# A change to a kernel

A Trainium2 kernel in raw Bass. Each change is traced through the code before it is run; then its result is given, and at the end why.

## The inputs

From the reference program:

~~~python
kernel_name = 'mk_prb_d2_jaxref_r8_79e052'
~~~

The reference program's inputs, by name, type and shape:

~~~text
L0_attn_x: float32 [2, 1024, 256]
L0_attn_A_log: float32 [256, 16]
L0_attn_D_param: float32 [256]
L0_attn_x_proj_w: float32 [160, 256]
L0_attn_dt_proj_w: float32 [256, 128]
L0_attn_dt_proj_b: float32 [256]
L0_ffn_router_w: float32 [8, 256]
L0_ffn_gate_w: float32 [8, 176, 256]
L0_ffn_up_w: float32 [8, 176, 256]
L0_ffn_down_w: float32 [8, 256, 176]
L1_attn_wq_sem: float32 [256, 1024]
L1_attn_wk_sem: float32 [256, 1024]
L1_attn_wq_geo: float32 [256, 1024]
L1_attn_wk_geo: float32 [256, 1024]
L1_attn_wv: float32 [256, 2048]
L1_attn_wo: float32 [2048, 256]
L1_attn_gate_logit: float32 [16]
L1_ffn_gate_w: float32 [60, 256]
L1_ffn_shared_gate_w: float32 [1, 256]
L1_ffn_w13: float32 [60, 352, 256]
L1_ffn_w2: float32 [60, 256, 176]
L1_ffn_se_gate_up_w: float32 [1408, 256]
L1_ffn_se_down_w: float32 [256, 704]
~~~

## The kernel

This version passes the check below. Parts that the changes do not touch are left out, as marked.

~~~python
from contextlib import ExitStack
import numpy as np
import concourse.bass as bass
from concourse import mybir
F32 = mybir.dt.float32
F32R = mybir.dt.float32r
BF16 = mybir.dt.bfloat16
I32 = mybir.dt.int32
U32 = mybir.dt.uint32
ALU = mybir.AluOpType
ACT = mybir.ActivationFunctionType
AX = mybir.AxisListType
P = 128
BATCH, SEQ, D = 2, 1024, 256
T = BATCH * SEQ
NT = T // P
DC = D // P
NG = 4
GT = NT // NG
EPS = 1e-5
STATES, RANK = 16, 128
E0, E1 = 8, 60
# ... lines 23 to 36 left out
HEADS, QK = 16, 64
class Route:
    def __init__(self, tiles_n, slots, result, etab_dram, w13_dram, w2_dram, routed, n_weights):
        self.tiles_n, self.routed, self.n_weights = tiles_n, routed, n_weights
# ... lines 41 to 50 left out
def build(nc, x_in, a_log, d_param, xproj, dtproj, dt_bias, w13_0, w2_0,
          router1, w13_1, w2_1, shared13, shared2, wqk, wv_pairs, wo_h, gate_logit, rope, out):
    ctx = ExitStack()
    with ctx:
        def sb(name, shape, dt=F32):
            return ctx.enter_context(nc.sbuf_tensor(name, shape, dt))
        def sem(name):
            return ctx.enter_context(nc.semaphore(name))
        def dram(name, shape, dt=F32):
            return nc.dram_tensor(name, shape, dt).ap()
        ps = ctx.enter_context(nc.psum_tensor("ps", [P, 8, 512], F32))
# ... lines 62 to 71 left out
        ident_b = sb("ident_b", [P, P], BF16)
        before = sb("before", [P, P], BF16)
        ones_b = sb("ones_b", [P, P], BF16)
        zero_b = sb("zero_b", [P, P], BF16)
# ... lines 76 to 83 left out
        def sb0(name, shape, dt=F32):
            return base0.enter_context(nc.sbuf_tensor(name, shape, dt))
# ... lines 86 to 183 left out
        def sbk(name, shape, dt=F32):
            return ctx1.enter_context(nc.sbuf_tensor(name, shape, dt))
        ctx1 = ExitStack()
        xnr = sbk("xnr", [P, DC, T], F32R)
        xnl = sbk("xnl", [P, DC, T], F32R)
        gsc = sbk("gsc", [P, 2, HEADS])
# ... lines 190 to 200 left out
        def sba(name, shape, dt=F32):
            return att.enter_context(nc.sbuf_tensor(name, shape, dt))
# ... lines 203 to 208 left out
        xnT1 = until_heads.enter_context(nc.sbuf_tensor("xnT1", [P, DC, T], F32))
        until_heads.close()
        qkr = sba("qkr", [P, 2, 2, SEQ], F32R)
        qkl = sba("qkl", [P, 2, 2, SEQ], F32R)
        wraw = sba("wraw", [P, 2, DC, P])
        wr = sba("wr", [P, 2, 2, DC, P], F32R)
        wl = sba("wl", [P, 2, 2, DC, P], F32R)
        wvraw = sba("wvraw", [P, DC, 2 * P])
        wvr = sba("wvr", [P, DC, 2 * P], F32R)
        wvl = sba("wvl", [P, DC, 2 * P], F32R)
        woraw = sba("woraw", [P, D])
        wor = sba("wor", [P, 2, D], F32R)
        wol = sba("wol", [P, 2, D], F32R)
        rope_t = sba("rope_t", [P, 2, SEQ])
        otr = sba("otr", [P, 2 * P], F32R)
        otl = sba("otl", [P, 2 * P], F32R)
        sw = sba("sw", [P, 2, 512])
# ... lines 226 to 232 stand in the diff
        pb = sbo("pb", [P, 2, SEQ])
        v = sbo("v", [P, 8, 2 * P])
        pt = [sbo("pt0", [P, 6, 2 * P]), sbo("pt1", [P, 8, 2 * P])]
        R1 = Route(TILES1, sorted1, result1, etab1, w13_1, w2_1, TILES1, E1)
        route_buffers(R1, 1, E1, K1, lambda n, sh, dt=F32: route_early[n] if n in route_early else sbo(n, sh, dt), E1 + 1,
                            lambda n, sh, dt=F32: kept[n], E1 + 1)
        iota_b = sbo("iota_b", [P, E1], BF16)
# ... lines 240 to 245 left out
        def sbm(name, shape, dt=F32):
            return over3.enter_context(nc.sbuf_tensor(name, shape, dt))
        ring_buffers(R1, 1, lambda n, sh, dt=F32: early[n] if n in early else sbm(n, sh, dt))
# ... lines 249 to 259 left out
        s_x = [sem(f"x_loaded{g}") for g in range(NG)]
# ... lines 261 to 265 left out
        s_xn = sem("xn_ready")
# ... lines 267 to 294 left out
        s_mask = sem("mask_made")
        s_par1 = sem("params1_loaded")
        s_gate = sem("gate_step")
        s_gact = sem("gate_exp")
        s_xnT1_ps = sem("xn1T_in_psum")
        s_xnT1 = sem("xn1T_copied")
        s_split = sem("xn1_split")
        s_wraw = sem("head_weights_loaded")
        s_wsc = sem("head_weights_scaled")
        s_ws = sem("head_weights_split")
        s_wor = sem("wo_loaded")
        s_wos = sem("wo_split")
        s_rnd = sem("weights_rounded")
        s_wvraw = sem("value_weights_loaded")
        s_wvr = sem("value_weights_rounded")
        s_wvs = sem("value_weights_split")
# ... lines 311 to 316 stand in the diff
        s_b6 = sem("bank6_filled")
        s_otr = sem("output_rounded")
        s_e6 = sem("bank6_taken")
        s_b7 = sem("bank7_filled")
        s_a7 = sem("bank7_swapped")
        s_e7 = sem("bank7_taken")
        s_t2 = sem("rotated")
        s_cols = sem("slot_columns_copied")
        s_staged = sem("token_tile_staged")
        s_rot = sem("rotation_added")
# ... lines 327 to 330 left out
        s_w1 = sem("weights1_step")
        s_w1a = sem("weights1_exp")
        s_xnr = sem("xn1_rounded")
# ... lines 334 to 339 stand in the diff
        s_shs = sem("shared_weights_split")
        s_shgu = sem("shared_gate_up_ready")
        s_sht = sem("shared_tanh_ready")
# ... lines 343 to 348 left out
        def w(eng, s, value):
            if not isinstance(value, int) or value > 0:
                eng.wait_ge(s, value)
# ... lines 352 to 358 left out
        def route_dve(v, r):
            n = [0]
            def step(ins):
                n[0] += 1
                ins.then_inc(r.step, 1)
                v.wait_ge(r.step, n[0])
# ... lines 365 to 385 left out
            v.tensor_tensor(r.cumx[:], r.cum[:], r.m[:], ALU.subtract).then_inc(r.m_ready, 1)
# ... lines 387 to 393 left out
            half = r.E // 2
# ... lines 395 to 407 left out
        def route_pe(pe, r):
            pe.wait_ge(r.m_ready, 1)
            half = r.E // 2
# ... lines 411 to 593 left out
        def shared_splits(g):
            def first():
                g.wait_ge(s_shw, 32)
            def piece(m):
                if m < 2 * DC * 2:
                    sl = (slice(None), m // 4, slice((m % 4) * 352, (m % 4 + 1) * 352))
                    split_piece(g, m, sh_raw13[sl], sh13[0][sl], sh13[1][sl])
                else:
                    sl = (slice(None), slice((m % 2) * 3, (m % 2) * 3 + 3))
# ... lines 603 to 614 left out
        def shared_down(pe, n):
# ... lines 616 to 619 left out
            for tile in range(4):
                bank, cols = total_bank(block, tile)
# ... lines 622 to 647 left out
        def shared_dve(v):
# ... lines 649 to 660 left out
            def add_block(block):
                v.wait_ge(s_shdn, SHC * (block + 1))
                w(v, R1.added, done[0])
                for tile in range(4):
                    i = 4 * block + tile
                    bank, cols = total_bank(block, tile)
                    v.scalar_tensor_tensor(xr[:, i, :], ps[:, bank, cols], R1.weight[:, i, K1:K1 + 1], xr[:, i, :],
                                           ALU.mult, ALU.add).then_inc(R1.shared_added, 1)
                added_blocks[0] = block + 1
            for n in range(UNITS):
# ... lines 671 to 673 left out
                v.scalar_tensor_tensor(sh_ga[0:rows, n % 2], sh_th[0:rows, n % 2], 1.0, ps[0:rows, gate, :], ALU.add, ALU.mult).then_inc(s_shg, 1)
                v.wait_ge(s_shg, n + 1)
                w(v, s_shhr, n - 1)
                v.scalar_tensor_tensor(sh_h[0:rows, n % 2], sh_ga[0:rows, n % 2], 0.5, ps[0:rows, up, :], ALU.mult, ALU.mult).then_inc(s_shh, 1)
# ... lines 678 to 681 left out
                v.tensor_tensor(sh_hl[0:rows, n % 3], sh_h[0:rows, n % 2], sh_hr[0:rows, n % 3].bitcast(F32), ALU.subtract).then_inc(s_shhl, 1)
# ... lines 683 to 702 left out
        def piece_fill(pair, hh, p):
            return second_fill(pair, p) if hh else first_fill(pair, (Q0, K0, Q1, K1_)[p])
# ... lines 705 to 718 left out
        def first_heads(hp):
            return isinstance(hp, int) and hp == 0
        def last_pair(hp):
            return isinstance(hp, int) and hp == PAIRS_H - 1
        def three(pe, out_ap, a_r, a_l, b_r, b_l, start, stop):
# ... lines 724 to 729 stand in the diff
                if qt == 4:
                    w(pe, s_ql, 4 * it + 4)
                if qt == 8:
                    w(pe, s_ql, 4 * it + 6)
                qn = qt % 8
                bank = 2 * (qt % 2)
                for c in range(0, qn + 1, 4):
                    cols = min(4, qn + 1 - c) * P
# ... lines 738 to 759 stand in the diff
                    t0 = b * SEQ + (2 * m + a) * P
                    o = ps[:, 7, a * 2 * P:(a + 1) * 2 * P]
                    for c in range(DC):
                        last = three(pe, o, xnr[:, c, t0:t0 + P], xnl[:, c, t0:t0 + P], wvr[:, c], wvl[:, c], c == 0, c == DC - 1)
                last.then_inc(s_b7, 1)
# ... lines 765 to 779 left out
            def project_out(it, g, slot):
                pe.wait_ge(s_e6, project_fill(it, g) - 1)
                for a in range(2):
# ... lines 783 to 800 stand in the diff
                next_b = ((c + 1) % 4) // 2
                for qt in range(8):
                    transposes(it, qt)
                    if qt < 6:
                        scores(it, qt + 2, hh)
                    elif not last:
                        scores(it, qt + 2, 1 - hh)
                    if qt % 2 == 0:
                        p, g = qt // 2, qt // 2 - 1
                        if not last:
                            if p == 0 and next_b == 0:
                                pe.wait_ge(s_ws, 2 * hp + c // 3 * 2 + (1 - hh) + 1)
# ... lines 813 to 815 left out
                        elif not first(it):
                            if hh == 1:
                                pe.wait_ge(s_e7, value_fill(pair, 3))
                            output(it - 1, 3, 1 - hh)
                    else:
                        g = qt // 2 - 1
                        if g >= 0:
                            if g == 0 and b == 0:
                                pe.wait_ge(s_wos, 2 * hp + hh + 1)
                            project_out(it, g, hh)
                        elif not first(it):
                            project_out(it - 1, 3, 1 - hh)
                        if hh == 0:
                            m = qt // 2
                            if m == 0 and b == 0:
                                pe.wait_ge(s_wvs, hp + 1)
                            values(m, b, value_fill(pair, m))
# ... lines 833 to 838 stand in the diff
                    act.wait_ge(s_T, CHUNKS * it + ci + 1)
                    g = qt // 2
                    if qt % 2 == 0 and j0 == 0:
                        w(act, s_b6, output_fill(it, g - 2) if g >= 2 else output_fill(it - 1, g + 2))
                    cols = slice((qt % 2) * P, (qt % 2 + 1) * P)
                    act.copy(pt[g % 2][:, j0:j1, cols], ps[:, 4 + ci % 2, 0:(j1 - j0) * P].rearrange("p (j q) -> p j q", q=P)).then_inc(s_pl, 1)
            def exp_tile(it, qt, par):
# ... lines 846 to 849 left out
                    w(act, s_T, CHUNKS * it - (2, 0)[qt])
                qn, par = qt % 8, par if qt < 8 else 1 - par
                cols = (qn + 1) * P
# ... lines 853 to 863 stand in the diff
            def output(it, g):
                act.wait_ge(s_b6, output_fill(it, g))
                act.copy(otr[:], ps[:, 6, 0:2 * P]).then_inc(s_otr, 1)
            def softmax_sums(i):
# ... lines 868 to 880 stand in the diff
            exp_tile(0, 0, 0)
            exp_tile(0, 1, 0)
            def body(hp, c, last):
                it, pair, hh = 4 * hp + c, 2 * hp + c // 2, c % 2
                n0 = 4 * (it + 1)
# ... lines 886 to 890 left out
                for qt in range(8):
                    probs(it, qt)
                    if qt % 2 == 0:
                        p = qt // 2
                        if qt > 0 and not last:
                            rounded(n0 + p - 1, p - 1, 1 - hh)
                        elif qt == 0 and not first(it):
                            rounded(4 * it + 3, 3, hh)
# ... lines 899 to 905 stand in the diff
                            exp_tile(it, qt + 2, hh)
                        if qt != 2:
                            take_output(qt)
                    elif qt < 6 or not last:
# ... lines 910 to 926 stand in the diff
                step(last)
# ... lines 928 to 933 stand in the diff
            step(v.tensor_copy(idx_b[:], r.idx[:, :, 0:K1].rearrange("p i k -> p k i")))
            for k in range(K1):
# ... lines 936 to 941 stand in the diff
            step(v.tensor_tensor_scan(r.cum[:].rearrange("p e i -> p (e i)"), r.keep[:].rearrange("p e i -> p (e i)"),
                                      r.m[:].rearrange("p e i -> p (e i)"), 0.0, ALU.mult, ALU.add))
            v.tensor_tensor(r.cumx[:], r.cum[:], r.m[:], ALU.subtract).then_inc(r.m_ready, 1)
            return done
        def route1_ranks(v, done):
            r = R1
            def step(ins):
                done[0] += 1
                ins.then_inc(r.step, 1)
                v.wait_ge(r.step, done[0])
# ... lines 952 to 958 left out
            half = E1 // 2
# ... lines 960 to 967 left out
            def step(ins):
                done[0] += 1
                ins.then_inc(r.step, 1)
                v.wait_ge(r.step, done[0])
            step(v.tensor_tensor(r.prod[:], r.rank[:], r.hot[:, k], ALU.mult))
            step(v.tensor_reduce(r.slotf[:, k, :], r.prod[:].rearrange("p e i -> p i e"), AX.X, ALU.add))
        def route1_table(v, done):
            r = R1
            def step(ins):
                done[0] += 1
                ins.then_inc(r.step, 1)
                v.wait_ge(r.step, done[0])
            v.tensor_copy(r.slot[:], r.slotf[:]).then_inc(r.slots_ready, 1)
            step(v.tensor_scalar(r.ecmp[:], r.upto[:], iota_p[:, 0:1], None, ALU.is_le))
            step(v.tensor_reduce(r.ecol[:, 0:1], r.ecmp[:], AX.X, ALU.add))
            step(v.tensor_scalar(r.ecol[:, 1:2], r.ecol[:, 0:1], float(E1 - 1), None, ALU.min))
            v.tensor_copy(r.ecoli[:], r.ecol[:, 1:2]).then_inc(r.tiles_known, 1)
        def weights1(v):
            v.wait_ge(s_w1a, NT + 2)
            v.tensor_scalar(R1.weight[:, :, K1], R1.weight[:, :, K1], 1.0, None, ALU.add).then_inc(s_w1, 1)
            v.wait_ge(s_w1, 1)
            v.reciprocal(R1.weight[:, :, K1:6], R1.weight[:, :, K1:6]).then_inc(s_w1, 1)
# ... lines 990 to 1001 stand in the diff
                dve.wait_ge(s_qr, n + 1)
                o = (slice(None), buf, p % 2, slice((p // 2) * 512, (p // 2 + 1) * 512))
                dve.tensor_tensor(qkl[o], t1[:, p % 2, :], qkr[o].bitcast(F32), ALU.subtract).then_inc(s_ql, 1)
            def turned(n, p, bank=7):
                dve.wait_ge(s_a7, n + 1)
                w(dve, s_ql, n - 1)
                dve.tensor_tensor(t1[:, p % 2, :], ps[:, bank, :], rope_t[:, 0, (p // 2) * 512:(p // 2 + 1) * 512], ALU.mult).then_inc(s_e7, 1)
            def values(m, fill):
                dve.wait_ge(s_b7, fill)
                dve.tensor_copy(v[:, 2 * m:2 * m + 2, :].rearrange("p i d -> p (i d)"), ps[:, 7, :]).then_inc(s_e7, 1)
            def output(it, g):
                dve.wait_ge(s_otr, 4 * it + g + 1)
                dve.tensor_tensor(otl[:], ps[:, 6, 0:2 * P], otr[:].bitcast(F32), ALU.subtract).then_inc(s_e6, 1)
            def add_out(it, g, b_out, par):
                dve.wait_ge(s_b6, project_fill(it, g))
                for a in range(2):
                    qn = 2 * g + a
                    i = b_out * 8 + qn
                    last = dve.scalar_tensor_tensor(xr[:, i, :], ps[:, 6, a * D:(a + 1) * D], rinv[:, par, qn:qn + 1], xr[:, i, :], ALU.mult, ALU.add)
                last.then_inc(s_e6, 1)
            def invert(it, g, par):
# ... lines 1023 to 1065 stand in the diff
                prev_b = ((c + 3) % 4) // 2
                n0 = 4 * (it + 1)
                for qt in range(8):
                    if qt < 6 or not last:
                        max_tile(it, qt + 2, hh)
# ... lines 1071 to 1082 left out
                    else:
# ... lines 1084 to 1089 left out
                        if hh == 0:
                            values(qt // 2, value_fill(pair, qt // 2))
                    if first_heads(hp) and c < 2 and qt in (3, 7):
                        route1_slots(dve, routed, 2 * c + qt // 4)
                    if first_heads(hp) and c == 1 and qt == 7:
                        route1_table(dve, routed)
                    if first_heads(hp) and c == 2 and qt == 1:
# ... lines 1097 to 1115 stand in the diff
        def att_pool(g):
            def rotate(it, p, fill):
                n = 4 * it + p
                g.wait_ge(s_a7, n + 1)
                g.tensor_tensor(sw[64:128, p % 2, :], sw[64:128, p % 2, :], rope_t[64:128, 1, (p // 2) * 512:(p // 2 + 1) * 512], ALU.mult).then_inc(s_t2, 1)
                g.wait_ge(s_t2, n + 1)
                g.wait_ge(s_e7, fill)
                g.tensor_tensor(t1[64:128, p % 2, :], t1[64:128, p % 2, :], sw[64:128, p % 2, :], ALU.add).then_inc(s_rot, 1)
            g.wait_ge(s_par1, 64)
            for p in range(4):
                rotate(0, p, p + 1)
            def scatter(tile, part, before):
                g.tensor_tensor(fence[:], iota_p[:], iota_p[:], ALU.add).then_inc(s_cols, 1)
                g.tensor_copy(slot_cols[:].unsqueeze(2), R1.slot[:, 2 * part:2 * part + 2, bass.ds(tile, 1)]).then_inc(s_cols, 1)
                if part == 0:
                    g.tensor_copy(staged[:], xn[:, bass.ds(tile, 1), :].rearrange("p o d -> p (o d)")).then_inc(s_staged, 1)
                    g.wait_ge(s_staged, tile + 1)
                g.wait_ge(s_cols, 3 * before + 2)
                g.tensor_tensor(fence[:], iota_p[:], iota_p[:], ALU.add).then_inc(s_cols, 1)
                for k in range(2):
                    g.indirect_dma_start(R1.slots, bass.IndirectOffsetOnAxis(ap=slot_cols[:, k:k + 1], axis=0),
                                         staged[:], None).then_inc(R1.scattered, 16)
                g.wait_ge(R1.scattered, 32 * before + 32)
                g.wait_ge(s_cols, 3 * before + 3)
            def body(hp, c, last):
                it = 4 * hp + c
                g.wait_ge(s_rot, 4 * it + 4)
                if not first_heads(hp):
                    scatter(2 * hp + c // 2, c % 2, it)
                elif c >= 2:
# ... lines 1146 to 1155 stand in the diff
            def load_qk(h):
                w(sp, s_ws, h)
                sp.dma_start(wraw[:], wqk[bass.ds(h, 1)].rearrange("o p a c n -> (o p) a c n")).then_inc(s_wraw, 16)
            def load_values(hp):
                w(sp, s_wvs, hp)
                sp.dma_start(wvraw[:], wv_pairs[bass.ds(hp, 1)].rearrange("o p c n -> (o p) c n")).then_inc(s_wvraw, 16)
            def load_wo(h):
                w(sp, s_wos, h)
                sp.dma_start(woraw[:], wo_h[bass.ds(h, 1)].rearrange("o p n -> (o p) n")).then_inc(s_wor, 16)
# ... lines 1165 to 1177 left out
        def _(sp):
            for g in range(NG):
                sp.dma_start(xr[:, g * GT:(g + 1) * GT, :],
                             x_in[g * GT * P:(g + 1) * GT * P, :].rearrange("(i p) d -> p i d", p=P)).then_inc(s_x[g], 16)
            sp.wait_ge(s_const, 1)
            zero_fill(sp, R0)
            sp.wait_ge(s_bcc, NG)
# ... lines 1185 to 1187 left out
            def c_row(b, j):
                for q in range(2):
                    it = 2 * j + q
                    w(sp, s_hc, 2 * it - 2)
                    sp.dma_start(crow[:, q, :], c_rows[bass.ds(it - b * STATES, 1), b * SEQ:(b + 1) * SEQ]
                                 .to_broadcast([P, SEQ])).then_inc(s_crow[q], 16)
# ... lines 1194 to 1199 left out
            sp.dma_start(rw1[:], router1).then_inc(s_par1, 16)
            sp.dma_start(rope_t[:], rope).then_inc(s_par1, 16)
            sp.dma_start(gsc[:, 0, :], gate_logit.to_broadcast([P, HEADS])).then_inc(s_par1, 16)
            sp.dma_start(gsc[:, 1, :], gate_logit.to_broadcast([P, HEADS])).then_inc(s_par1, 16)
# ... lines 1204 to 1214 left out
            for q in range(NG):
                sp.wait_ge(R1.shared_added, (q + 1) * GT)
                sp.wait_ge(R1.added, (q + 1) * GT * K1)
                sp.dma_start(out[q * GT * P:(q + 1) * GT * P, :].rearrange("(i p) d -> p i d", p=P),
                             xr[:, q * GT:(q + 1) * GT, :]).then_inc(s_out, 16)
            sp.wait_ge(s_out, 16 * NG)
            for q in range(RING):
                sp.wait_ge(R1.stored[q], 16 * R1.routed // RING + R1.stored_before)
# ... lines 1223 to 1225 left out
        def _(g):
            n = [0]
            def step(ins):
                n[0] += 1
                ins.then_inc(s_const, 1)
                g.wait_ge(s_const, n[0])
# ... lines 1232 to 1245 left out
            for q in range(NG):
                g.wait_ge(s_var, q + 1)
                g.tensor_tensor(stat[:, 1, q * GT:(q + 1) * GT], stat[:, 0, q * GT:(q + 1) * GT],
                                neg_half[:, q * GT:(q + 1) * GT], ALU.pow).then_inc(s_rstd, 1)
            route_pool(g, R0)
            def weigh(b, j):
                for q in range(2):
                    it = 2 * j + q
                    g.wait_ge(s_crow[q], 16 * (j + 1))
                    for c in range(DC):
                        g.wait_ge(s_scan, 2 * it + c + 1)
                        w(g, s_ysum, 2 * it + c - 3)
                        g.tensor_tensor(hc[:, q, c], state[:, q, c], crow[:, q], ALU.mult).then_inc(s_hc, 1)
# ... lines 1259 to 1261 left out
            gather_pool(g, R0, range(GT))
            for q in range(NG):
                if q < NG - 1:
                    gather_pool(g, R0, range((q + 1) * GT, (q + 2) * GT))
# ... lines 1266 to 1278 stand in the diff
            gather_pool(g, R1, range(NT))
        N_CONST = 10
        @block.vector
        def _(v):
            def ln(layer):
                def statistics(q):
                    sl = slice(q * GT, (q + 1) * GT)
                    n = 2 * (layer * NG + q)
                    if layer == 0:
                        v.wait_ge(s_x[q], 16)
                    else:
                        gather_dve(v, R0, range(q * GT, (q + 1) * GT))
                        v.wait_ge(R0.added, GT * (q + 1))
                    for i in range(q * GT, (q + 1) * GT):
                        last = v.bn_stats(bn[:, i, :], xr[:, i, :])
                    last.then_inc(s_ln, 1)
                    v.wait_ge(s_ln, n + 1)
                    for i in range(q * GT, (q + 1) * GT):
                        last = v.bn_aggr(mean_var[:, i, :], bn[:, i, :])
                    last.then_inc(s_ln, 1)
                    v.wait_ge(s_ln, n + 2)
                    v.tensor_scalar(stat[:, 0, sl], mean_var[:, sl, 1], EPS, None, ALU.add).then_inc(s_var, 1)
                def normalise(q):
                    v.wait_ge(s_rstd, layer * NG + q + 1)
                    for i in range(q * GT, (q + 1) * GT):
                        last = v.tensor_scalar(xn[:, i, :], xr[:, i, :], mean_var[:, i, 0:1], stat[:, 1, i:i + 1], ALU.subtract, ALU.mult)
                    last.then_inc(s_xn, 1)
                for q in range(NG):
# ... lines 1307 to 1312 stand in the diff
            for q in range(NG):
                v.wait_ge(s_xb, q + 1)
                v.tensor_copy(bcT[:, q * 512:(q + 1) * 512], ps[0:BCR, 6 + q % 2, :]).then_inc(s_bcc, 1)
# ... lines 1316 to 1322 left out
            v.tensor_tensor(R0.weight[:, :, 0], R0.top[:, :, 1], R0.top[:, :, 0], ALU.subtract).then_inc(s_w0, 1)
            for p in range(BATCH * DC):
# ... lines 1325 to 1327 left out
                for k in range(4):
                    v.wait_ge(s_spa, 5 * p + 2 + k)
                    w(v, s_sp, 4 * p + k)
                    v.scalar_tensor_tensor(quads[k], quads[k], FLOORS[k], quads[k - 1] if k else ex, ALU.add, ALU.mult).then_inc(s_sp, 1)
                v.wait_ge(s_sp, 4 * p + 4)
                v.scalar_tensor_tensor(delta[:, c, cols], quads[3], LEAD, pos, ALU.mult, ALU.add).then_inc(s_delta, 1)
                if c == DC - 1:
                    for n in range(b * (TB // 2), (b + 1) * (TB // 2)):
                        v.wait_ge(s_dlT, n + 1)
                        v.tensor_tensor(dxT[:, 2 * n:2 * n + 2, :], ps[:, 6 + n % 2, :].rearrange("p (a d) -> p a d", a=2),
                                        xn[:, 2 * n:2 * n + 2, :], ALU.mult).then_inc(s_dxT, 1)
            v.wait_ge(s_w0, 2)
            v.tensor_scalar(R0.weight[:, :, 0], R0.weight[:, :, 1], 1.0, None, ALU.add).then_inc(s_w0, 1)
# ... lines 1341 to 1343 left out
            def scan(it, q, c):
# ... lines 1345 to 1347 left out
                v.tensor_tensor_scan(state[:, q, c], decay[:, q, c],
                                     ps[:, 4 + 2 * c:6 + 2 * c, :].rearrange("p a t -> p (a t)"), 0.0,
                                     ALU.mult, ALU.add).then_inc(s_scan, 1)
            def last_block(b, it, q):
                w(v, s_dbx, 2 * it - 2)
                v.tensor_scalar(dbxT[:, q, TB - 1, :], dxT[:, b * TB + TB - 1, :], b_col[:, b * TB + TB - 1, bass.ds(it - b * STATES, 1)],
                                None, ALU.mult).then_inc(s_dbxL, 1)
# ... lines 1355 to 1363 left out
            def take_sums(b):
                for c in range(DC):
                    v.wait_ge(s_ysum, 2 * (b + 1) * STATES + c - 1)
                    v.scalar_tensor_tensor(delta[:, c, b * SEQ:(b + 1) * SEQ], xnT[:, c, b * SEQ:(b + 1) * SEQ],
                                           dpar[:, c:c + 1], ps[:, 2 * c:2 * c + 2, :].rearrange("p a t -> p (a t)"),
                                           ALU.mult, ALU.add).then_inc(s_yT, 1)
# ... lines 1370 to 1380 left out
            for i in range(NT // 2):
                v.wait_ge(s_yT_ps, i + 1)
                v.tensor_tensor(xr[:, 2 * i:2 * i + 2, :], xr[:, 2 * i:2 * i + 2, :],
                                ps[:, i % 2, :].rearrange("p (a d) -> p a d", a=2), ALU.add).then_inc(s_yadd, 1)
# ... lines 1385 to 1391 stand in the diff
                ins.then_inc(s_gate, 1)
                v.wait_ge(s_gate, gs[0])
            v.wait_ge(s_gact, 1)
            gstep(v.tensor_scalar(gsc[:], gsc[:], 1.0, None, ALU.add))
# ... lines 1396 to 1401 stand in the diff
            experts_dve(v, R1)
            shared_dve(v)
        @block.scalar
        def _(act):
# ... lines 1406 to 1411 left out
            act.activation(alog[:], alog[:], ACT.Exp).then_inc(s_aneg, 1)
            act.wait_ge(s_aneg, 1)
            act.mul(aneg[:], alog[:], -1.0).then_inc(s_aneg, 1)
            for q in range(NG + 1):
# ... lines 1416 to 1420 left out
                if q:
                    act.wait_ge(s_xd, q)
                    act.copy(dtT[:, (q - 1) * 512:q * 512], ps[:, 4 + (q - 1) % 2, :]).then_inc(s_xdc, 1)
            act.wait_ge(s_const, N_CONST + 4)
            for p in range(BATCH * DC):
# ... lines 1426 to 1433 left out
                act.activation(ex, ex, ACT.Exp, scale=-1.0).then_inc(s_spa, 1)
# ... lines 1435 to 1439 left out
            act.activation(R0.weight[:, :, 1], R0.weight[:, :, 0], ACT.Exp).then_inc(s_w0, 1)
            act.wait_ge(s_aneg, 2)
            act.wait_ge(s_col, 1)
            def terms(b, j):
                for q in range(2):
# ... lines 1445 to 1454 left out
                    for c in range(DC):
                        w(act, s_scan, 2 * it + c - 3)
                        act.activation(decay[:, q, c], delta[:, c, b * SEQ:(b + 1) * SEQ], ACT.Exp,
# ... lines 1458 to 1465 stand in the diff
                        last = act.copy(xnT1[:, c, q * 512:(q + 1) * 512], ps[:, (q % 2) * 2 + c, :])
                    last.then_inc(s_xnT1, 1)
                    for c in range(DC):
                        last = act.copy(xnr[:, c, q * 512:(q + 1) * 512], ps[:, (q % 2) * 2 + c, :])
# ... lines 1470 to 1479 stand in the diff
        @block.tensor
        def _(pe):
            pe.wait_ge(s_const, N_CONST)
            for q in range(NG + 1):
                if q < NG:
                    pe.wait_ge(s_xn, q + 1)
# ... lines 1486 to 1515 left out
            pe.wait_ge(s_xdc, NG)
            for p in range(2):
                dt_piece(p)
            pe.wait_ge(s_bcc, NG)
# ... lines 1520 to 1587 left out
            for q in range(NG + 1):
                if q < NG:
                    pe.wait_ge(s_xn, NG + q + 1)
                    if q >= 2:
                        pe.wait_ge(s_xnr, q - 1)
                    for c in range(DC):
                        for i in range(GT):
                            last = pe.transpose(ps[:, (q % 2) * 2 + c, i * P:(i + 1) * P], xn[:, q * GT + i, c * P:(c + 1) * P], ident[:])
                    last.then_inc(s_xnT1_ps, 1)
                if q:
# ... lines 1598 to 1608 stand in the diff
                shared_gate_up(pe, 0)
            experts_pe(pe, R1, first_shared)
            shared_pe(pe)
def layouts(v):
# ... lines 1613 to 1624 left out
    q = np.concatenate([heads(v['L1_attn_wq_sem'], QK), heads(v['L1_attn_wq_geo'], QK)], axis=3)
    k = np.concatenate([heads(v['L1_attn_wk_sem'], QK), heads(v['L1_attn_wk_geo'], QK)], axis=3)
    wv = v['L1_attn_wv'].reshape(DC, P, HEADS // 2, 2 * P).transpose(2, 1, 0, 3)
    half = QK // 2
# ... lines 1629 to 1655 left out
~~~

## The check

Each version is built for the chip and then run in the instruction-level simulator with its race detector on. The run must end, and the outputs must be finite and agree with the reference within bounds. A version can fail by a data race, a semaphore race, a deadlock, NaN or inf, wrong values, a read of memory that it has not written, or a refusal by the build. The simulator fills memory that was never written with NaN and refuses most reads of bytes that still belong to an earlier tile.

## Change 1, to the kernel above

~~~diff
--- before.py
+++ after.py
@@ -226,7 +226,7 @@
         slot_cols = sba("slot_cols", [P, 2], U32)
         staged = sba("staged", [P, D])
         fence = sba("fence", [P, 1])
-        maskb = sba("maskb", [P, P], BF16)
+        mask = sba("mask", [P, P])
         over = ExitStack()
         def sbo(name, shape, dt=F32):
             return over.enter_context(nc.sbuf_tensor(name, shape, dt))
@@ -311,6 +311,7 @@
         s_wor2 = sem("wo_rounded")
         s_S = sem("scores_ready")
         s_max = sem("max_ready")
+        s_masked = sem("scores_masked")
         s_exp = sem("exp_ready")
         s_T = sem("probs_transposed")
         s_pl = sem("probs_copied")
@@ -334,6 +335,7 @@
         s_logit = sem("logits1_copied")
         s_top = sem("top_differences_ready")
         s_rank = sem("ranks1_taken")
+        s_kept = sem("scan_mask_made")
         R1.shared_added = sem('shared_added')
         s_shw = sem("shared_weights_loaded")
         s_shr = sem("shared_weights_rounded")
@@ -724,6 +726,13 @@
             pe.matmul(out_ap, a_r, b_r, start=start, stop=False)
             pe.matmul(out_ap, a_l, b_r, start=False, stop=False)
             return pe.matmul(out_ap, a_r, b_l, start=False, stop=stop)
+        FIRST_BANK = (6, 7, 0, 1)
+        def query_key(pe, p, target_b, slot, bank):
+            which, half = p % 2, p // 2
+            sl = slice(target_b * SEQ + half * 512, target_b * SEQ + half * 512 + 512)
+            for c in range(DC):
+                last = three(pe, ps[:, bank, :], wr[:, slot, which, c], wl[:, slot, which, c], xnr[:, c, sl], xnl[:, c, sl], c == 0, c == DC - 1)
+            last.then_inc(s_b7, 1)
         def att_pe(pe):
             def scores(it, qt, buf):
                 w(pe, s_exp, 8 * it + qt - 1)
@@ -738,22 +747,11 @@
                     o = ps[:, bank + c // 4, 0:cols]
                     qs = slice(qn * P, (qn + 1) * P)
                     ks = slice(c * P, c * P + cols)
-                    last = three(pe, o, qkr[:, buf, 0, qs], qkl[:, buf, 0, qs], qkr[:, buf, 1, ks], qkl[:, buf, 1, ks],
-                                 True, qn // 4 != c // 4)
-                    if qn // 4 == c // 4:
-                        last = pe.matmul(ps[:, bank + c // 4, (qn - c) * P:(qn - c + 1) * P], ident_b[:], maskb[:], start=False, stop=True)
+                    last = three(pe, o, qkr[:, buf, 0, qs], qkl[:, buf, 0, qs], qkr[:, buf, 1, ks], qkl[:, buf, 1, ks], True, True)
                 last.then_inc(s_S, 1)
             def piece(p, target_b, slot, fill):
                 w(pe, s_e7, fill - 1)
-                query_key(p, target_b, slot, 7)
-            def query_key(p, target_b, slot, bank):
-                which, half = p % 2, p // 2
-                sl = slice(target_b * SEQ + half * 512, target_b * SEQ + half * 512 + 512)
-                for c in range(DC):
-                    last = three(pe, ps[:, bank, :], wr[:, slot, which, c], wl[:, slot, which, c], xnr[:, c, sl], xnl[:, c, sl], c == 0, c == DC - 1)
-                last.then_inc(s_b7, 1)
-            def first_piece(p):
-                query_key(p, 0, 0, p)
+                query_key(pe, p, target_b, slot, 7)
             def values(m, b, fill):
                 pe.wait_ge(s_e7, fill - 1)
                 for a in range(2):
@@ -783,18 +781,16 @@
                     sl = slice(a * P, (a + 1) * P)
                     last = three(pe, ps[:, 6, a * D:(a + 1) * D], otr[:, sl], otl[:, sl], wor[:, slot], wol[:, slot], True, True)
                 last.then_inc(s_b6, 1)
-            pe.wait_ge(s_ws, 1)
             pe.wait_ge(s_xnr, NG)
-            for p in range(4):
-                pe.wait_ge(s_split, p // 2 + 1)
-                first_piece(p)
+            pe.wait_ge(s_split, 2)
+            for p in range(2, 4):
+                query_key(pe, p, 0, 0, FIRST_BANK[p])
             route_pe(pe, R1)
-            pe.wait_ge(s_split, NG)
-            pe.wait_ge(s_mask, 1)
             pe.wait_ge(s_ql, 4)
             scores(0, 0, 0)
             scores(0, 1, 0)
             pe.wait_ge(s_rank, 1)
+            pe.wait_ge(s_split, NG)
             def body(hp, c, last):
                 it, pair = 4 * hp + c, 2 * hp + c // 2
                 b, hh = c // 2, c % 2
@@ -833,6 +829,11 @@
             heads_loop(pe, body)
             output(ITS - 1, 3, 1)
             project_out(ITS - 1, 3, 1)
+        def swap(act, n, p, fill, bank=7):
+            act.wait_ge(s_b7, fill)
+            w(act, s_rot, n - 1)
+            act.copy(sw[64:96, p % 2, :], ps[96:128, bank, :])
+            act.copy(sw[96:128, p % 2, :], ps[64:96, bank, :]).then_inc(s_a7, 1)
         def att_act(act):
             def probs(it, qt):
                 for ci, j0, j1 in chunks(qt):
@@ -853,11 +854,6 @@
                 bank = 2 * (qt % 2)
                 act.activation(pb[:, qt % 2, 0:cols], ps[:, bank:bank + 2, :].rearrange("p a n -> p (a n)")[:, 0:cols], ACT.Exp,
                                bias=negmax[:, par, qn:qn + 1], accum_out=rowsum[:, par, qn:qn + 1]).then_inc(s_exp, 1)
-            def swap(n, p, fill, bank=7):
-                act.wait_ge(s_b7, fill)
-                w(act, s_rot, n - 1)
-                act.copy(sw[64:96, p % 2, :], ps[96:128, bank, :])
-                act.copy(sw[96:128, p % 2, :], ps[64:96, bank, :]).then_inc(s_a7, 1)
             def rounded(n, p, buf):
                 act.wait_ge(s_rot, n + 1)
                 act.copy(qkr[:, buf, p % 2, (p // 2) * 512:(p // 2 + 1) * 512], t1[:, p % 2, :]).then_inc(s_qr, 1)
@@ -868,13 +864,15 @@
                 act.activation(soft[:], R1.logit[:, i, 0:E1], ACT.Exp, bias=neg_top[:, i:i + 1],
                                accum_out=R1.weight[:, i, 5:6]).then_inc(s_w1a, 1)
                 act.wait_ge(s_w1a, i + 1)
-            for p in range(4):
-                swap(p, p, p + 1, p)
-                if p == 0:
-                    act.wait_ge(s_split, NG)
-                    act.wait_ge(s_top, 2)
-                for i in range(4 * p, 4 * p + 4):
-                    softmax_sums(i)
+            act.wait_ge(s_split, NG)
+            for p in range(2):
+                rounded(p, p, 0)
+            for p in range(2, 4):
+                swap(act, p, p, p + 1, FIRST_BANK[p])
+            act.wait_ge(s_top, 2)
+            for i in range(NT):
+                softmax_sums(i)
+            for p in range(2, 4):
                 rounded(p, p, 0)
             act.activation(R1.weight[:, :, 0:K1], R1.weight[:, :, 0:K1], ACT.Exp).then_inc(s_w1a, 1)
             act.activation(R1.weight[:, :, K1], R1.logit[:, :, E1], ACT.Exp, scale=-1.0).then_inc(s_w1a, 1)
@@ -899,7 +897,7 @@
                         if qt == 6 and not last:
                             exp_tile(it, 8, hh)
                         if not last:
-                            swap(n0 + p, p, piece_fill(pair, hh, p))
+                            swap(act, n0 + p, p, piece_fill(pair, hh, p))
                         if qt == 2:
                             take_output(qt)
                         if qt < 6:
@@ -910,17 +908,21 @@
                         exp_tile(it, qt + 2, hh)
             heads_loop(act, body)
             output(ITS - 1, 3)
-        def route1_start(v):
+        def token_differences(v, q):
+            sl = slice(q * 512, (q + 1) * 512)
+            v.wait_ge(s_xnr, q + 1)
+            v.tensor_tensor(xnl[:, :, sl], xnT1[:, :, sl], xnr[:, :, sl].bitcast(F32), ALU.subtract).then_inc(s_split, 1)
+        def route1_start(v, while_indices):
             r, done = R1, [0]
             def step(ins):
                 done[0] += 1
                 ins.then_inc(r.step, 1)
                 v.wait_ge(r.step, done[0])
-            step(v.memset(r.keep[:], 1.0))
-            step(v.memset(r.keep[:, :, 0:1], 0.0))
             step(v.memset(r.ecmp[:], 1.0))
             step(v.tensor_copy(iota_b[:], iota_e[:]))
             for q in range(NG):
+                if q == NG - 1:
+                    token_differences(v, q)
                 v.wait_ge(s_logit, q + 1)
                 for i in range(q * GT, (q + 1) * GT):
                     last = v.max(r.top[:, i, :], r.logit[:, i, 0:E1])
@@ -928,6 +930,7 @@
                 for i in range(q * GT, (q + 1) * GT):
                     last = v.max_index(r.idx[:, i, :], r.top[:, i, :], r.logit[:, i, 0:E1])
                 step(last)
+            v.wait_ge(s_kept, 2)
             v.tensor_scalar(neg_top[:], r.top[:, :, 0], -1.0, None, ALU.mult).then_inc(s_top, 1)
             v.tensor_tensor(r.weight[:, :, 0:K1], r.top[:, :, 0:K1], r.top[:, :, 0:1].to_broadcast([P, NT, K1]),
                             ALU.subtract).then_inc(s_top, 1)
@@ -936,6 +939,7 @@
                 last = v.tensor_tensor(r.hot[:, k], iota_b[:].unsqueeze(2).to_broadcast([P, E1, NT]),
                                        idx_b[:, k].unsqueeze(1).to_broadcast([P, E1, NT]), ALU.is_equal)
             step(last)
+            while_indices()
             step(v.tensor_tensor(r.m[:], r.hot[:, 0], r.hot[:, 1], ALU.add))
             for k in range(2, K1):
                 step(v.tensor_tensor(r.m[:], r.m[:], r.hot[:, k], ALU.add))
@@ -990,12 +994,35 @@
             v.wait_ge(s_w1, 2)
             v.tensor_tensor(R1.weight[:, :, 0:K1], R1.weight[:, :, 0:K1], R1.weight[:, :, 5:6].to_broadcast([P, NT, K1]), ALU.mult).then_inc(s_w1, 1)
             v.wait_ge(s_w1, 3)
+        def split_qk(v, h, slot):
+            v.wait_ge(s_wraw, (h + 1) * 16)
+            for part in range(2):
+                sl = slice(part * QK, (part + 1) * QK)
+                last = v.tensor_scalar(wraw[:, 0, :, sl], wraw[:, 0, :, sl], gsc[:, part, bass.ds(h, 1)], None, ALU.mult)
+            last.then_inc(s_wsc, 1)
+            v.wait_ge(s_wsc, h + 1)
+            v.tensor_copy(wr[:, slot], wraw[:]).then_inc(s_rnd, 1)
+            v.wait_ge(s_rnd, h + 1)
+            v.tensor_tensor(wl[:, slot], wraw[:], wr[:, slot].bitcast(F32), ALU.subtract).then_inc(s_ws, 1)
+        def split_values(v, hp):
+            v.wait_ge(s_wvraw, (hp + 1) * 16)
+            v.tensor_copy(wvr[:], wvraw[:]).then_inc(s_wvr, 1)
+            v.wait_ge(s_wvr, hp + 1)
+            v.tensor_tensor(wvl[:], wvraw[:], wvr[:].bitcast(F32), ALU.subtract).then_inc(s_wvs, 1)
+        def split_wo(v, h, slot):
+            v.wait_ge(s_wor, (h + 1) * 16)
+            v.tensor_copy(wor[:, slot], woraw[:]).then_inc(s_wor2, 1)
+            v.wait_ge(s_wor2, h + 1)
+            v.tensor_tensor(wol[:, slot], woraw[:], wor[:, slot].bitcast(F32), ALU.subtract).then_inc(s_wos, 1)
         def att_dve(dve):
             def max_tile(it, qt, par):
                 qn, par = qt % 8, par if qt < 8 else 1 - par
                 cols = (qn + 1) * P
                 bank = 2 * (qt % 2)
                 dve.wait_ge(s_S, 8 * it + qt + 1)
+                diagonal = ps[:, bank + qn // 4, (qn % 4) * P:(qn % 4 + 1) * P]
+                dve.tensor_tensor(diagonal, diagonal, mask[:], ALU.add).then_inc(s_masked, 1)
+                dve.wait_ge(s_masked, 8 * it + qt + 1)
                 dve.tensor_reduce(negmax[:, par, qn:qn + 1], ps[:, bank:bank + 2, :].rearrange("p a n -> p (a n)")[:, 0:cols], AX.X, ALU.max,
                                   negate=True).then_inc(s_max, 1)
             def rest(n, p, buf):
@@ -1023,43 +1050,23 @@
                 dve.wait_ge(s_exp, 8 * it + 4 * g + 4)
                 dve.reciprocal(rinv[:, par, 4 * g:4 * g + 4], rowsum[:, par, 4 * g:4 * g + 4]).then_inc(s_rinv, 1)
                 dve.wait_ge(s_rinv, 2 * it + g + 1)
-            def split_qk(h, slot):
-                dve.wait_ge(s_wraw, (h + 1) * 16)
-                for part in range(2):
-                    sl = slice(part * QK, (part + 1) * QK)
-                    last = dve.tensor_scalar(wraw[:, 0, :, sl], wraw[:, 0, :, sl], gsc[:, part, bass.ds(h, 1)], None, ALU.mult)
-                last.then_inc(s_wsc, 1)
-                dve.wait_ge(s_wsc, h + 1)
-                dve.tensor_copy(wr[:, slot], wraw[:]).then_inc(s_rnd, 1)
-                dve.wait_ge(s_rnd, h + 1)
-                dve.tensor_tensor(wl[:, slot], wraw[:], wr[:, slot].bitcast(F32), ALU.subtract).then_inc(s_ws, 1)
-            def split_values(hp):
-                dve.wait_ge(s_wvraw, (hp + 1) * 16)
-                dve.tensor_copy(wvr[:], wvraw[:]).then_inc(s_wvr, 1)
-                dve.wait_ge(s_wvr, hp + 1)
-                dve.tensor_tensor(wvl[:], wvraw[:], wvr[:].bitcast(F32), ALU.subtract).then_inc(s_wvs, 1)
-            def split_wo(h, slot):
-                dve.wait_ge(s_wor, (h + 1) * 16)
-                dve.tensor_copy(wor[:, slot], woraw[:]).then_inc(s_wor2, 1)
-                dve.wait_ge(s_wor2, h + 1)
-                dve.tensor_tensor(wol[:, slot], woraw[:], wor[:, slot].bitcast(F32), ALU.subtract).then_inc(s_wos, 1)
-            split_qk(0, 0)
-            routed = route1_start(dve)
-            turned(0, 0, 0)
-            turned(1, 1, 1)
-            split_values(0)
+            turned(0, 0, FIRST_BANK[0])
+            turned(1, 1, FIRST_BANK[1])
+            token_differences(dve, 2)
+            def second_pieces():
+                rest(0, 0, 0)
+                turned(2, 2, FIRST_BANK[2])
+                rest(1, 1, 0)
+                turned(3, 3, FIRST_BANK[3])
+            routed = route1_start(dve, second_pieces)
             route1_ranks(dve, routed)
-            rest(0, 0, 0)
-            turned(2, 2, 2)
-            rest(1, 1, 0)
-            turned(3, 3, 3)
-            split_wo(0, 0)
             rest(2, 2, 0)
             rest(3, 3, 0)
+            dve.wait_ge(s_mask, 2)
             max_tile(0, 0, 0)
             max_tile(0, 1, 0)
-            split_qk(1, 1)
-            split_wo(1, 1)
+            split_qk(dve, 1, 1)
+            split_wo(dve, 1, 1)
             def body(hp, c, last):
                 it, pair = 4 * hp + c, 2 * hp + c // 2
                 b, hh = c // 2, c % 2
@@ -1097,19 +1104,19 @@
                         weights1(dve)
                     if qt == 3 and c == 2 and not last_pair(hp):
                         dve.wait_ge(s_b7, piece_fill(pair - 1, 1, 3))
-                        split_qk(2 * hp + 2, 0)
+                        split_qk(dve, 2 * hp + 2, 0)
                     if qt == 1 and c == 3 and not last_pair(hp):
                         dve.wait_ge(s_b7, first_fill(pair, V67))
-                        split_qk(2 * hp + 3, 1)
+                        split_qk(dve, 2 * hp + 3, 1)
                     if qt == 3 and c == 3 and not last_pair(hp):
                         dve.wait_ge(s_b7, first_fill(pair, V67))
-                        split_values(hp + 1)
+                        split_values(dve, hp + 1)
                     if qt == 5 and c == 3 and not last_pair(hp):
                         dve.wait_ge(s_b6, project_fill(it - 1, 3))
-                        split_wo(2 * hp + 2, 0)
+                        split_wo(dve, 2 * hp + 2, 0)
                     if qt == 3 and c == 0 and not first(it):
                         dve.wait_ge(s_b6, project_fill(it - 1, 3))
-                        split_wo(2 * hp + 1, 1)
+                        split_wo(dve, 2 * hp + 1, 1)
             heads_loop(dve, body)
             output(ITS - 1, 3)
             add_out(ITS - 1, 3, 1, 1)
@@ -1146,10 +1153,12 @@
                     if c == 2:
                         g.wait_ge(R1.zeroed, 16 * R1.zero_dmas)
                         g.wait_ge(R1.slots_ready, 1)
-                    for part in range(2):
-                        scatter(c - 2, part, 2 * (c - 2) + part)
-                if not last:
-                    for p in range(4):
+                    scatter(c - 2, 0, 2 * (c - 2))
+                for p in range(4):
+                    if p == 2 and first_heads(hp) and c >= 2:
+                        g.wait_ge(s_rot, 4 * it + 6)
+                        scatter(c - 2, 1, 2 * (c - 2) + 1)
+                    if not last:
                         rotate(it + 1, p, piece_fill(2 * hp + c // 2, c % 2, p))
             heads_loop(g, body)
         def att_sp(sp):
@@ -1266,13 +1275,12 @@
                 g.wait_ge(s_var, NG + q + 1)
                 g.tensor_tensor(stat[:, 1, q * GT:(q + 1) * GT], stat[:, 0, q * GT:(q + 1) * GT],
                                 neg_half[:, q * GT:(q + 1) * GT], ALU.pow).then_inc(s_rstd, 1)
-            for q in range(NG):
-                sl = slice(q * 512, (q + 1) * 512)
-                g.wait_ge(s_xnr, q + 1)
-                g.tensor_tensor(xnl[:, :, sl], xnT1[:, :, sl], xnr[:, :, sl].bitcast(F32), ALU.subtract).then_inc(s_split, 1)
-            g.affine_select(out=maskb[:], in_=zero_b[:], compare_op=ALU.is_ge, fill=-1e9, base=0,
+            g.wait_ge(s_xn, 2 * NG)
+            g.memset(mask[:], 0.0).then_inc(s_mask, 1)
+            g.wait_ge(s_mask, 1)
+            g.affine_select(out=mask[:], in_=mask[:], compare_op=ALU.is_ge, fill=-1e9, base=0,
                             pattern=[[-1, P]], channel_multiplier=1).then_inc(s_mask, 1)
-            g.wait_ge(s_mask, 1)
+            g.wait_ge(s_mask, 2)
             att_pool(g)
             g.wait_ge(s_e6, ALL_OUTPUTS)
             experts_pool(g, R1, shared_splits(g))
@@ -1307,6 +1315,8 @@
                     statistics(q)
                     if q:
                         normalise(q - 1)
+                    if layer == 1 and q >= 2:
+                        token_differences(v, q - 2)
                 normalise(NG - 1)
             ln(0)
             v.wait_ge(s_const, N_CONST)
@@ -1385,7 +1395,6 @@
             experts_dve(v, R0)
             v.wait_ge(s_yadd, NT // 2)
             v.wait_ge(R1.zeroed, 16 * R1.zero_dmas)
-            ln(1)
             gs = [0]
             def gstep(ins):
                 gs[0] += 1
@@ -1396,6 +1405,13 @@
             gstep(v.reciprocal(gsc[:], gsc[:]))
             gstep(v.tensor_scalar(gsc[:, 1, :], gsc[:, 1, :], -1.0, 1.0, ALU.mult, ALU.add))
             gstep(v.tensor_scalar(gsc[:], gsc[:], QK ** -0.5, None, ALU.mult))
+            split_qk(v, 0, 0)
+            split_values(v, 0)
+            split_wo(v, 0, 0)
+            v.memset(R1.keep[:], 1.0).then_inc(s_kept, 1)
+            v.wait_ge(s_kept, 1)
+            v.memset(R1.keep[:, :, 0:1], 0.0).then_inc(s_kept, 1)
+            ln(1)
             att_dve(v)
             v.wait_ge(s_e6, ALL_OUTPUTS)
             v.wait_ge(s_e7, ALL_BANK7)
@@ -1458,8 +1474,13 @@
                                        scale=aneg[:, c, bass.ds(n, 1)]).then_inc(s_dec, 1)
             state_pairs(act, terms)
             experts_act(act, R0)
+            act.wait_ge(s_par1, 64)
+            act.activation(gsc[:], gsc[:], ACT.Exp, scale=-1.0).then_inc(s_gact, 1)
             act.wait_ge(R1.zeroed, 16 * R1.zero_dmas)
             for q in range(NG + 1):
+                if q == NG - 1:
+                    for p in range(2):
+                        swap(act, p, p, p + 1, FIRST_BANK[p])
                 if q < NG:
                     act.wait_ge(s_xnT1_ps, q + 1)
                     for c in range(DC):
@@ -1470,10 +1491,8 @@
                     last.then_inc(s_xnr, 1)
                 if q:
                     act.wait_ge(R1.logits_ready, q)
-                    act.copy(R1.logit[:, (q - 1) * GT:q * GT, :], ps[:, 3 + q, 0:GT * (E1 + 1)]
+                    act.copy(R1.logit[:, (q - 1) * GT:q * GT, :], ps[:, 5 - q % 2, 0:GT * (E1 + 1)]
                              .rearrange("p (i e) -> p i e", e=E1 + 1)).then_inc(s_logit, 1)
-            act.wait_ge(s_par1, 64)
-            act.activation(gsc[:], gsc[:], ACT.Exp, scale=-1.0).then_inc(s_gact, 1)
             att_act(act)
             experts_act(act, R1)
             shared_act(act)
@@ -1598,11 +1617,18 @@
                     if q == 1:
                         pe.wait_ge(s_par1, 64)
                     pe.wait_ge(s_xnT1, q)
+                    if q >= 3:
+                        pe.wait_ge(s_logit, q - 2)
                     for i in range((q - 1) * GT, q * GT):
                         for c in range(DC):
-                            last = pe.matmul(ps[:, 3 + q, (i % GT) * (E1 + 1):(i % GT + 1) * (E1 + 1)], xnT1[:, c, i * P:(i + 1) * P],
+                            last = pe.matmul(ps[:, 5 - q % 2, (i % GT) * (E1 + 1):(i % GT + 1) * (E1 + 1)], xnT1[:, c, i * P:(i + 1) * P],
                                              rw1[:, c, :], start=c == 0, stop=c == DC - 1)
                     last.then_inc(R1.logits_ready, 1)
+                if q == 2:
+                    pe.wait_ge(s_ws, 1)
+                    pe.wait_ge(s_split, 1)
+                    for p in range(2):
+                        query_key(pe, p, 0, 0, FIRST_BANK[p])
             att_pe(pe)
             def first_shared():
                 pe.wait_ge(s_shs, SHARED_SPLITS)
~~~

### Trace

**Step 1. Hunks in order.**
- `maskb` BF16 becomes `mask` F32 `[P, P]`, 512 bytes per partition against 256.
- New semaphores `s_masked` and `s_kept`.
- `query_key`, `swap`, `split_qk`, `split_values` and `split_wo` move out so other blocks can call them; `FIRST_BANK = (6, 7, 0, 1)`.
- `scores` loses the identity-times-mask matmul; `three` closes its group itself.
- `att_pe` issues only pieces 2 and 3, and its waits on `s_split` are rearranged.
- `att_act`: rounds 0 and 1, swaps 2 and 3, sums, then rounds 2 and 3.
- `token_differences` moves from GpSimd to VectorE; the `keep` memsets move before `ln(1)`.
- `max_tile` adds the mask in PSUM.
- `att_dve` calls `second_pieces` inside `route1_start`.
- The Pool scatter is split around the rotations; the mask is made after `s_xn`.
- The gate exponent and the first weight splits run before `ln(1)`.
- Logit banks become `5 - q % 2`, with waits on `s_logit`.

**Step 2. Logit banks.** Trips q=1,2,3,4 write banks 4,5,4,5. Trip 3 reuses bank 4 after `pe.wait_ge(s_logit, q - 2)`, which is 1; trip 4 waits for 2. ACT copies with the same index, so bank 4 is drained before its second fill. ACT's q=2 copy needs `logits_ready` 2, and TensorE issues that group before the query pieces. This order holds.

**Step 3. Can the early pieces deadlock?** TensorE at q=2 waits `s_ws` 1 and `s_split` 1. `split_qk(v, 0, 0)` precedes `ln(1)`. VectorE's `token_differences(v, 0)` runs in its q=2 trip and needs `s_xnr` 1, from ACT's q=0 trip, which needs only the first transposes. VectorE's q=3 trip needs `s_xnr` 2, from ACT q=1, and normalises tile groups 1 and 2 beforehand. ACT's q=3 trip waits `s_b7` 1 and 2, given by TensorE at the end of q=2. TensorE q=3 waits `s_xn` 8 and `s_xnr` 2, neither needing ACT's q=3 work. No cycle among these.

**Step 4. Banks 6 and 7 before those pieces.** Are the layer-0 experts still there? `s_xn` NG+3 follows `experts_dve(v, R0)` on VectorE, and `s_xnr` 1 follows `experts_act(act, R0)` on ACT. Both consumers have passed. Pieces 2 and 3 enter banks 0 and 1 after `pe.wait_ge(s_xnr, NG)`, so ACT's transposed copies are complete.

**Step 5. Inputs of the pieces.** Pieces 0 and 1 read columns 0:512 of `xnr` and `xnl`: `s_split` 1. Pieces 2 and 3 read 512:1024: `s_split` 2. Later columns are needed by the second batch, after `pe.wait_ge(s_split, NG)` ahead of the body. `scores(0, ...)` reads only `qkr` and `qkl`, covered by `s_ql` 4.

**Step 6. The first-head chain.** ACT swaps 0,1 at q=3. VectorE `turned(0)`, `turned(1)` give `s_e7` 1,2; Pool adds, `s_rot` 1,2. ACT waits `s_split` 4. Split 2 follows the two turns; split 3 stands in `route1_start` before the last logit wait, and needs only `s_xnr` 4. Then ACT rounds 0,1, giving `s_qr` 2, and swaps 2,3 with `s_rot` 1,2.

VectorE raises `s_top` before `while_indices()`, does `rest(0)`, `turned(2)` with `s_ql` 1, `rest(1)`, then `turned(3)` with `s_ql` 2. ACT's `s_top` wait comes after the swaps, so `s_a7` 4 arrives. TensorE's pieces 2 and 3 precede `route_pe`, so nothing waits on `m_ready` too early.

**Step 7. `route_pe` banks.** Its lines are left out. `m_ready` now follows all four turns and swaps and all logit copies, so any bank it takes has no live piece or logit. Ranks stay ahead of the body by `s_rank`.

**Step 8. Reuse of `xnT1` memory.** `until_heads.close()` is followed by `qkr`, so `qkr` may lie over `xnT1`. ACT writes `qkr` only after `s_split` NG and after copying all four logit groups, so both readers are past. Could `t1`, `sw`, `wvr` or `wor`, now written earlier, lie there too? `xnT1` holds 16384 bytes and `qkr` holds 16384. With `xnT1` alone in that stack, the overlap is `qkr` only. Lines 203 to 208 are left out, so this cannot be fully settled.

**Step 9. Moved writes before `ln(1)`.** `R1.keep` is written once there, in two ordered memsets (`s_kept` 1, 2), and the scan comes after a wait of 2. Its address against layer-0 gather buffers is not printed. The initial weight loads stand in hidden SP lines. `gsc` is loaded under `s_par1`; ACT waits 64 before its exponent, and VectorE waits `s_gact` 1.

**Step 10. Mask.** GpSimd clears it, waits `s_mask` 1, selects in place, and raises 2. VectorE waits 2 before the first tile. The add has one PSUM operand and one SBUF operand, fp32 output, which the Trainium skill allows; it warns that same-engine read-after-write needs a semaphore, and `dve.wait_ge(s_masked, 8 * it + qt + 1)` supplies it. Counts: tiles 0,1 give 1,2; it=0, qt=0 takes tile 2 and gives 3; qt=6 takes tile 8 and gives 9. They are consecutive. TensorE's next write to the bank pair waits on `s_exp`, after the maximum and exponent.

`[[-1, P]]` with multiplier 1 keeps key ≤ query and fills -1e9 elsewhere, the same causal mask. A closed start/stop group, then a VectorE overwrite, is sound, as the next group starts afresh.

**Step 11. Pool scatter.** In hp=0, c=2: part 0 has before=0, rotations 0 and 1 reach `s_rot` 4·2+6=14, then part 1 has before=1. c=3 uses 2 and 3; it=4 uses 4. `s_cols` advances three each and `staged` is refilled only at part 0. These close. Removing two `step` calls leaves `done` self-consistent.

**Step 12. Weighing.** No printed line gives a fault. The riskiest access is ACT's early `qkr` write over `xnT1`, closed by `act.wait_ge(s_split, NG)`. What remains is memory reuse and SP loading in hidden lines, for the splits and `keep` moved before `ln(1)`. The forecast is a pass, with a data race or a stale tile as the chief alternatives.

Verdict before the run: it passes the check (chance of passing: 71 in 100).

### Result

The version passed the check. It also gave the right result on a Trainium2 chip.

## Why change 1 passed

A near version failed with a data race:

~~~text
RaceCondition: Serialization hazard (Pool instruction with Q7 core 0 reading SBUF partitions 64-79 then Pool instruction with Q7 core 4 reading SBUF partitions 64-79): the earlier instruction is Pool instruction #183 and engine Pool is only synchronized with Pool instructions through #182 when the current instruction issues; two Q7 cores both reading, or both writing, the same 16 SBUF partitions at the same time can corrupt data and hang the Pool engine (seen on trn2 hardware). Make the Pool engine wait for the earlier instruction's completion before it issues the current one.
Earlier instruction:
[cut]
~~~

From that version to this one:

~~~diff
--- before.py
+++ after.py
@@ -1157,4 +1157,5 @@
                 for p in range(4):
                     if p == 2 and first_heads(hp) and c >= 2:
+                        g.wait_ge(s_rot, 4 * it + 6)
                         scatter(c - 2, 1, 2 * (c - 2) + 1)
                     if not last:
~~~

The fragile place is Pool's new order: rotations 0 and 1, `scatter(c - 2, 1, 2 * (c - 2) + 1)`, then rotations 2 and 3. A rotation's add works on `t1[64:128...]`, so core 0, counted from the start partition, has partitions 64-79. The scatter's first instruction, the `fence[:]` add from `iota_p[:]`, starts at partition 0, so core 4 has 64-79.

The rule comes from the message: two cores must not both read, or both write, the same 16 partitions at once. The Trainium skill adds that consecutive Pool instructions are no barrier between cores.

The near version lacks `g.wait_ge(s_rot, 4 * it + 6)`. Its message puts core 0 then core 4 on 64-79, with Pool synchronized only through #182. Likely #182 is the multiply, waited for through `s_t2`, and #183 is rotation 1's add; the later one is likely the fence add, whose text is cut.

The count fits. On entry `s_rot` is 4·it+4, and two rotations bring 4·it+6: 14 at it=2, 18 at it=3. The other crossings hold too: `g.wait_ge(s_rot, 4 * it + 4)` precedes the first scatter, and each scatter ends on `g.wait_ge(R1.scattered, 32 * before + 32)` for its two DMAs and `g.wait_ge(s_cols, 3 * before + 3)` for its last fence add. The kernel before the change ran both scatters between those waits.

The trace in hindsight. Step 11 came nearest: it recounted the wait correctly as "`s_rot` 4·2+6=14" and the before values, but it checked counts only. It never asked which Q7 cores touch partitions 64-79 on either side of the wait, so the line that decides the case was counted and not explained. Step 12 named the `qkr` write over `xnT1` as the riskiest access; the near version's run points to the scatter among the rotations. Steps 7, 8 and 9 rested partly on left-out lines: the banks of `route_pe`, the memory under `xnT1` and `keep`, and the SP loads. The pass shows no race or stale read there in the simulator, and the chip run gave the right result.

To carry over. When Pool work on operands starting at partition 64 is interleaved with Pool work starting at partition 0, count the Q7 cores from each start and check that Pool waits for the earlier instruction's completion at every crossing, in both directions.
